# A change to a kernel

A Trainium2 kernel in Tile. Each change is traced through the code before it is run; then its result is given, and at the end why.

## The inputs

The reference program's inputs, by name, type and shape:

~~~text
x: float32 [16, 128, 256]
ctx_2048: float32 [16, 128, 256]
mask_BxS2_bk0: bool [16, 128]
L0_xattn_wq: float32 [256, 256]
L0_xattn_bq: float32 [256]
L0_xattn_wkv: float32 [512, 256]
L0_xattn_bkv: float32 [512]
L0_xattn_wp: float32 [256, 256]
L0_xattn_bp: float32 [256]
L0_ffn_attn_norm_w: float32 [256]
L0_ffn_q_w: float32 [2048, 256]
L0_ffn_k_w: float32 [512, 256]
L0_ffn_v_w: float32 [512, 256]
L0_ffn_o_w: float32 [256, 2048]
L0_ffn_q_norm_w: float32 [128]
L0_ffn_k_norm_w: float32 [128]
L0_ffn_ffn_norm_w: float32 [256]
L0_ffn_gate_w: float32 [8, 256]
L0_ffn_wg: float32 [8, 176, 256]
L0_ffn_wu: float32 [8, 176, 256]
L0_ffn_wd: float32 [8, 256, 176]
L1_ffn_w_gate: float32 [1024, 256]
L1_ffn_w_up: float32 [1024, 256]
L1_ffn_w_down: float32 [256, 1024]
L1_ffn_subln_weight: float32 [1024]
L2_xattn_q_w: float32 [256, 256]
L2_xattn_q_b: float32 [256]
L2_xattn_k_w: float32 [256, 256]
L2_xattn_k_b: float32 [256]
L2_xattn_v_w: float32 [256, 256]
L2_xattn_v_b: float32 [256]
L2_xattn_k_img_w: float32 [256, 256]
L2_xattn_k_img_b: float32 [256]
L2_xattn_v_img_w: float32 [256, 256]
L2_xattn_v_img_b: float32 [256]
L2_xattn_o_w: float32 [256, 256]
L2_xattn_o_b: float32 [256]
L2_xattn_norm_q_w: float32 [256]
L2_xattn_norm_k_w: float32 [256]
L2_xattn_norm_k_img_w: float32 [256]
L2_ffn_A: float32 [64, 16, 256]
L2_ffn_B: float32 [64, 256, 16]
L2_ffn_W: float32 [256, 256]
L2_ffn_bias: float32 [256]
L3_xattn_Wq: float32 [256, 256]
L3_xattn_bq: float32 [256]
L3_xattn_Wkv: float32 [256, 512]
L3_xattn_bkv: float32 [512]
L3_xattn_Wp: float32 [256, 256]
L3_xattn_bp: float32 [256]
L3_ffn_gate_w: float32 [8, 256]
L3_ffn_expert_gate: float32 [8, 176, 256]
L3_ffn_expert_up: float32 [8, 176, 256]
L3_ffn_expert_down: float32 [8, 256, 176]
L3_ffn_shared_gate: float32 [352, 256]
L3_ffn_shared_up: float32 [352, 256]
L3_ffn_shared_down: float32 [256, 352]
~~~

## The kernel

This version passes the check below. Parts that the changes do not touch are left out, as marked.

~~~python
from contextlib import contextmanager
import numpy as np
import concourse.bacc as bacc
import concourse.bass as bass
import concourse.tile as tile
from concourse import mybir
from concourse.bass_utils import run_bass_kernel_spmd
from concourse.masks import make_identity
F32 = mybir.dt.float32
BF16 = mybir.dt.bfloat16
F16 = mybir.dt.float16
I16 = mybir.dt.int16
U8 = mybir.dt.uint8
U32 = mybir.dt.uint32
AF = mybir.ActivationFunctionType
ALU = mybir.AluOpType
AX = mybir.AxisListType
PSUM = bass.MemoryType.PSUM
P = 128
NT = 16
D = 256
NH = 16
T = NT * P
MAGIC = 12582912.0
LN255 = 5.541263545158426
NEG = -1e30
class Net:
    def __init__(self, tc, pools, ins, out):
        self.tc, self.nc, self.i, self.out = tc, tc.nc, ins, out
        self.const, self.small = pools
        self.small0 = self.small
        self.ps = self.tag = None
        self.setup()
    def setup(self):
        nc, i = self.nc, self.i
        c = self.const
        self.ident = c.tile([P, P], F32, name="ident")
        make_identity(nc, self.ident)
        self.identb = c.tile([P, P], BF16, name="identb")
        nc.vector.tensor_copy(self.identb, self.ident)
        self.mhalf = c.tile([P, NH], F32, name="mhalf")
        nc.gpsimd.memset(self.mhalf, -0.5)
        self.unmagic = c.tile([P, 1], F32, name="unmagic")
        nc.gpsimd.memset(self.unmagic, -MAGIC)
        self.ones = c.tile([P, P], F32, name="ones")
        nc.gpsimd.memset(self.ones, 1.0)
        self.hmask = c.tile([P, 8], F32, name="hmask")
# ... lines 48 to 52 left out
        self.iota = c.tile([P, 64], F32, name="iota")
        nc.gpsimd.iota(self.iota, pattern=[[1, 64]], base=0, channel_multiplier=0,
                       allow_small_or_imprecise_dtypes=True)
        self.causal = c.tile([P, P], F32, name="causal")
# ... lines 57 to 59 left out
        self.x = [c.tile([P, D], F32, name=f"x{t}", tag=f"x{t}") for t in range(NT)]
        self.ctxT = c.tile([P, 2, T], F32, name="ctxT")
    def load_x(self):
        for t in range(NT):
            self.nc.sync.dma_start(self.x[t], self.i["x"][t])
            if t % 4 == 1:
                g = t // 4
                self.nc.sync.dma_start(
                    self.ctxT[:, :, g * 512:(g + 1) * 512],
                    self.i["ctxT"][:, g * 512:(g + 1) * 512].rearrange("(c p) t -> p c t", p=P))
    def load(self, name, shape, tag, pattern=None, dtype=F32, pool=None, src=None, **kw):
        t = (pool or self.w).tile(shape, dtype, name=f"w_{name}", tag=tag)
        a = self.i[name] if src is None else src
        self.nc.sync.dma_start(t, a.rearrange(pattern, **kw) if pattern else a)
        return t
    def rows(self, name, tag, cols=None):
        a = self.i[name]
        if cols is not None:
            a = a[cols]
        n = a.shape[0]
        t = self.w.tile([P, n], F32, name=f"r_{name}", tag=tag)
        self.nc.sync.dma_start(t, a.partition_broadcast(P))
        return t
    def cols(self, name, tag):
        n = self.i[name].shape[0] // P
        t = self.w.tile([P, n], F32, name=f"c_{name}", tag=tag)
        self.nc.sync.dma_start(t, self.i[name].rearrange("(c p) -> p c", p=P))
        return t
    @contextmanager
    def stream(self, name, bufs=2, small=3, tag=None):
        with (self.tc.tile_pool(name=name, bufs=bufs) as pool,
              self.tc.tile_pool(name=f"{name}_s", bufs=small) as sm):
            yield pool, sm, tag or name
    def side_by_side(self, starts):
        running, step = [], 0
        while running or any(k >= step for k in starts):
            running += [(st, make(self.enter(st))) for st, make in starts.get(step, ())]
            still = []
            for st, gen in running:
                self.enter(st)
                try:
                    next(gen)
                    still.append((st, gen))
                except StopIteration:
                    pass
            running, step = still, step + 1
    def run_all(self, gen):
        for _ in gen:
            pass
    def enter(self, stream):
        pool, self.small, self.tag = stream
        return pool
    def s(self, n=1, name="sm", dtype=F32):
        return self.small.tile([P, n], dtype, name=name, tag=f"{name}{n}")
    @contextmanager
    def psum(self, **bufs):
        with self.tc.tile_pool(name="psum", bufs=1, space=PSUM) as self.ps:
            self.bufs = bufs
            yield
            self.ps = None
    def bank(self, shape, tag, name, dtype=F32):
        return self.ps.tile(shape, dtype, name=name, tag=tag, bufs=self.bufs[tag])
    def mm(self, shape, name="mm", dtype=F32):
        return self.bank(shape, self.tag or "mm", name, dtype)
    def tp(self, shape, name="tp", dtype=F32):
        return self.bank(shape, self.tag or ("tp" if "tp" in self.bufs else "mm"), name, dtype)
    def sc(self, shape, name="sc", dtype=F32):
        return self.bank(shape, "sc", name, dtype)
    def rpow(self, out, in_, scale, eps):
        nc = self.nc
        n = out.shape[-1]
        v = self.s(n, "rp")
        nc.gpsimd.tensor_scalar(v, in_, scale, eps, ALU.mult, ALU.add)
        nc.gpsimd.tensor_tensor(out, v, self.mhalf[:, :n], ALU.pow)
    def layernorm(self, t, pool):
        nc = self.nc
        st = self.small.tile([P, 6], F32, name="ln_st", tag="ln_st")
        nc.vector.bn_stats(st, self.x[t])
        mv = self.small.tile([P, 2], F32, name="ln_mv", tag="ln_mv")
        nc.vector.bn_aggr(mv, st)
        r = self.s(1, "ln_r")
        self.rpow(r, mv[:, 1:2], 1.0, 1e-5)
        h = pool.tile([P, D], F32, name="ln_h", tag="ln_h")
        nc.vector.tensor_scalar(h, self.x[t], mv[:, 0:1], r, ALU.subtract, ALU.mult)
        return h
    def sumsq(self, in_, pool, n=D, junk=None):
        if junk is None:
            junk = pool.tile([P, n], F32, name="sq_junk", tag="sq_junk")
        ss = self.s(1, "ss")
        self.nc.scalar.activation(junk, in_, AF.Square, accum_out=ss)
        return ss
    def transposed(self, src, n, pool, name, scale=None, shift=None, dtype=F32, tag=None, bufs=None, act=False):
        nc = self.nc
        out = pool.tile([P, n, P], dtype, name=name, tag=tag or name, **({"bufs": bufs} if bufs else {}))
        for j0 in range(0, n, 4):
            m = min(4, n - j0)
            ps = self.tp([P, m, P])
            for j in range(m):
                nc.tensor.transpose(ps[:, j, :], src[:, (j0 + j) * P:(j0 + j + 1) * P], self.ident)
            if act and scale is not None:
                for j in range(m):
                    nc.scalar.activation(out[:, j0 + j, :], ps[:, j, :], AF.Identity,
                                         scale=scale[:, j0 + j:j0 + j + 1])
            elif act and shift is not None:
                nc.scalar.activation(out[:, j0:j0 + m, :], ps, AF.Identity, bias=self.unmagic)
            elif act:
                nc.scalar.copy(out[:, j0:j0 + m, :], ps)
            elif scale is not None:
                for j in range(m):
                    nc.vector.tensor_scalar(out[:, j0 + j, :], ps[:, j, :],
                                            scale[:, j0 + j:j0 + j + 1], None, ALU.mult)
            elif shift is not None:
                nc.vector.tensor_scalar(out[:, j0:j0 + m, :], ps, shift, None, ALU.add)
            elif (j0 // 4) % 2 == 0:
                nc.scalar.copy(out[:, j0:j0 + m, :], ps)
            else:
                nc.vector.tensor_copy(out[:, j0:j0 + m, :], ps)
        return out
    def matmul_acc(self, ps, pairs):
        n = len(pairs)
        for j, (a, b) in enumerate(pairs):
            self.nc.tensor.matmul(ps, a, b, start=(j == 0), stop=(j == n - 1))
    def quant(self, src, n, pool, name, floor=1e-8, act=False):
        nc = self.nc
        am = self.s(1, "am")
        nc.vector.tensor_reduce(am, src, AX.X, ALU.max, apply_absolute_value=True)
        sc = self.s(1, "qs")
        nc.vector.tensor_scalar(sc, am, 1.0 / 127.0, floor, ALU.mult, ALU.max)
        r = self.s(1, "qr")
        nc.vector.reciprocal(r, sc)
        v = pool.tile([P, n], F32, name="qv", tag=f"qv{n}")
        nc.vector.tensor_scalar(v, src, r, MAGIC, ALU.mult, ALU.add)
        return sc, self.transposed(v, n // P, pool, name, shift=-MAGIC, dtype=BF16, act=act)
    def attention(self, qT, kT, v, scale, pool, per_row=False):
        nc = self.nc
        av = self.bank([P, NH, 17], "av", "av")
        for g in range(4):
            oc, hs = g // 2, slice(4 * (g % 2), 4 * (g % 2) + 4)
            kx = pool.tile([P, 4, P], F32, name="kx", tag="kx", bufs=2)
            nc.gpsimd.tensor_tensor(kx, kT[oc].unsqueeze(1).to_broadcast([P, 4, P]),
                                    self.hmask[:, hs].unsqueeze(2).to_broadcast([P, 4, P]), ALU.mult)
            ps = self.mm([P, 4, P], "scores")
            nc.tensor.matmul(ps, qT[:, oc, :], kx, start=True, stop=True)
            mx = self.s(4, "mx")
            nc.vector.tensor_reduce(mx, ps, AX.X, ALU.max, negate=per_row)
            p = pool.tile([P, 4, P], F32, name="p", tag="p", bufs=2)
            if per_row:
                nc.vector.tensor_scalar(mx, mx, scale, None, ALU.mult)
                for h in range(4):
                    nc.scalar.activation(p[:, h, :], ps[:, h, :], AF.Exp, bias=mx[:, h:h + 1], scale=scale)
            else:
                nc.vector.tensor_tensor(p, ps, mx.unsqueeze(2).to_broadcast([P, 4, P]), ALU.subtract)
                nc.scalar.activation(p, p, AF.Exp, scale=scale)
            yield
            pT = self.transposed(p.rearrange("p h k -> p (h k)"), 4, pool, "pT", bufs=1 if per_row else 2)
            for h in range(4):
                nc.tensor.matmul(av[:, 4 * g + h, :], pT[:, h, :], v[:, 4 * g + h, :], start=True, stop=True)
        rz = self.s(NH, "rz")
        nc.vector.reciprocal(rz, av[:, :, 16])
        o = pool.tile([P, NH, 16], F32, name="o", tag="o")
        nc.vector.tensor_tensor(o, av[:, :, 0:16], rz.unsqueeze(2).to_broadcast([P, NH, 16]), ALU.mult)
        return o.rearrange("p h d -> p (h d)")
    def values(self, ps, bias, pool):
        v = pool.tile([P, NH, 17], F32, name="v", tag="v", bufs=2)
        self.nc.gpsimd.memset(v[:, :, 16:17], 1.0)
        self.nc.vector.tensor_tensor(v[:, :, 0:16], ps.rearrange("p (h d) -> p h d", d=16),
                                     bias.rearrange("p (h d) -> p h d", d=16), ALU.add)
        return v
    def quant_weight(self, name, pool, tag):
        nc = self.nc
        w = self.load(name, [P, 2, D], "x1", "(c p) i -> p c i", p=P)
        am = self.s(2, "wam")
        nc.vector.tensor_reduce(am, w, AX.X, ALU.max, apply_absolute_value=True)
        s = self.s(2, "ws")
        nc.vector.tensor_scalar(s, am, 1.0 / 127.0, 1e-8, ALU.mult, ALU.max)
        r = self.s(2, "wr")
        nc.vector.reciprocal(r, s)
        v = pool.tile([P, 2, D], F32, name="wv", tag="wv")
        wT = self.w.tile([P, 2, D], BF16, name=f"{name}T", tag=f"{tag}T")
        sb = self.w.tile([P, D], F32, name=f"{name}s", tag=f"{tag}s")
        bc = pool.tile([P, 2, P], F32, name="wbc", tag="wbc")
        ps = self.tp([P, 2, D], "wtp")
        pb = self.mm([P, D], "wsb")
        for oc in range(2):
            nc.vector.tensor_scalar(v[:, oc, :], w[:, oc, :], r[:, oc:oc + 1], MAGIC, ALU.mult, ALU.add)
            for ic in range(2):
                nc.tensor.transpose(ps[:, ic, oc * P:(oc + 1) * P], v[:, oc, ic * P:(ic + 1) * P], self.ident)
            nc.vector.tensor_scalar(bc[:, oc, :], self.ones, s[:, oc:oc + 1], None, ALU.mult)
            nc.tensor.matmul(pb[:, oc * P:(oc + 1) * P], bc[:, oc, :], self.ident, start=True, stop=True)
        nc.vector.tensor_scalar(wT, ps, -MAGIC, None, ALU.add)
        nc.vector.tensor_copy(sb, pb)
        return wT, sb
    def l0_xattn_weights(self):
        w = {}
        with self.tc.tile_pool(name="l0x_q", bufs=1) as pool:
            w["q"], w["sq"] = self.quant_weight("L0_xattn_wq", pool, "l0q")
            w["p"], w["sp"] = self.quant_weight("L0_xattn_wp", pool, "l0p")
        w["kv"] = self.load("L0_xattn_wkvT", [P, 2, 512], "x2", "(c p) o -> p c o", p=P)
        w["bq"], w["bp"] = self.rows("L0_xattn_bq", "b0"), self.rows("L0_xattn_bp", "b1")
        w["bv"] = self.rows("L0_xattn_bkv", "b2", slice(D, 2 * D))
        w["bk"] = self.cols("L0_xattn_bkv", "bc0")
        return w
    def l0_xattn(self, t, w, pool):
        nc = self.nc
        ctx = [self.ctxT[:, ic, t * P:(t + 1) * P] for ic in range(2)]
        ps = self.mm([P, 2, P], "kT")
        for oc in range(2):
            self.matmul_acc(ps[:, oc, :], [(w["kv"][:, ic, oc * P:(oc + 1) * P], ctx[ic]) for ic in range(2)])
        kT = pool.tile([P, 2, P], F32, name="kT", tag="kT", bufs=2)
        for oc in range(2):
            nc.scalar.activation(kT[:, oc, :], ps[:, oc, :], AF.Identity, bias=w["bk"][:, oc:oc + 1])
        ps = self.mm([P, D])
        self.matmul_acc(ps, [(ctx[ic], w["kv"][:, ic, D:]) for ic in range(2)])
        v = self.values(ps, w["bv"], pool)
        h = self.layernorm(t, pool)
        sx, hT = self.quant(h, D, pool, "hT")
        yield
        ps = self.mm([P, D])
        self.matmul_acc(ps, [(hT[:, ic, :], w["q"][:, ic, :]) for ic in range(2)])
        q = pool.tile([P, D], F32, name="q", tag="q")
        nc.vector.scalar_tensor_tensor(q, ps, sx, w["sq"], ALU.mult, ALU.mult)
        nc.gpsimd.tensor_tensor(q, q, w["bq"], ALU.add)
        qT = self.transposed(q, 2, pool, "qT")
        yield
        o = yield from self.attention(qT, [kT[:, oc, :] for oc in range(2)], v, 0.25, pool)
        so, oT = self.quant(o, D, pool, "oT")
        ps = self.mm([P, D])
        self.matmul_acc(ps, [(oT[:, ic, :], w["p"][:, ic, :]) for ic in range(2)])
        y = pool.tile([P, D], F32, name="y", tag="q")
        nc.vector.scalar_tensor_tensor(y, ps, so, w["sp"], ALU.mult, ALU.mult)
        nc.gpsimd.tensor_tensor(self.x[t], self.x[t], w["bp"], ALU.add)
        nc.gpsimd.tensor_tensor(self.x[t], self.x[t], y, ALU.add)
    def moe_weights(self, layer, ne):
        n, tail = divmod(ne * 176, P)
        wgu = self.load(f"{layer}_wgu", [P, 2, ne, 352], "mgu", "(c p) (e n) -> p c e n", p=P, n=352)
        wd = self.w.tile([P, n + (tail > 0), D], F32, name=f"w_{layer}_wd", tag="md")
        src = self.i[f"{layer}_wd"]
        self.nc.sync.dma_start(wd[:, :n, :], src[:n * P].rearrange("(c p) d -> p c d", p=P))
        if tail:
            self.nc.sync.dma_start(wd[:tail, n, :], src[n * P:])
        gate = self.load(f"{layer}_gateT", [P, 2, 8], "gate", "(c p) e -> p c e", p=P)
        return gate, wgu, wd
    def moe(self, hT, weights, ne, eps, pool, abufs=2):
        nc = self.nc
        gate, wgu, wd = weights
        inner = 176
        width = ne * inner
        ps = self.mm([P, 8], "logits")
        self.matmul_acc(ps, [(hT[:, ic, :], gate[:, ic, :]) for ic in range(2)])
        nm = self.s(1, "nm")
        nc.vector.tensor_reduce(nm, ps, AX.X, ALU.max, negate=True)
        p, z = self.s(8, "gp"), self.s(1, "gz")
        nc.scalar.activation(p, ps, AF.Exp, bias=nm, accum_out=z)
        rz = self.s(1, "grz")
        nc.vector.reciprocal(rz, z)
        nc.vector.tensor_scalar(p, p, rz, None, ALU.mult)
        top = self.s(8, "gtop")
        nc.vector.max(top, p)
        idx = self.s(8, "gidx", U32)
        nc.vector.max_index(idx, top, p)
        fidx = self.s(2, "gfidx")
        nc.vector.tensor_copy(fidx, idx[:, :2])
        den, w = self.s(1, "gden"), self.s(2, "gw")
        nc.vector.tensor_scalar(den, top[:, 0:1], top[:, 1:2], eps, ALU.add, ALU.add)
        nc.vector.reciprocal(den, den)
        nc.vector.tensor_scalar(w, top[:, :2], den, 0.5, ALU.mult, ALU.mult)
        comb, one = pool.tile([P, ne], F32, name="comb", tag="comb"), self.s(8, "gone")
        nc.vector.tensor_scalar(comb[:, :8], self.iota[:, :8], fidx[:, 0:1], w[:, 0:1], ALU.is_equal, ALU.mult)
        nc.vector.tensor_scalar(one, self.iota[:, :8], fidx[:, 1:2], w[:, 1:2], ALU.is_equal, ALU.mult)
        nc.vector.tensor_tensor(comb[:, :8], comb[:, :8], one, ALU.add)
        if ne > 8:
            nc.gpsimd.memset(comb[:, 8:], 0.5)
        n, tail = divmod(width, P)
        act = pool.tile([P, (n + (tail > 0)) * P], F32, name="act", tag="act", bufs=abufs)
        if tail:
            nc.gpsimd.memset(act[:, width:], 0.0)
        for e in range(ne):
            if e % 2 == 0:
                yield
            gu = self.mm([P, 2 * inner], "gu")
            self.matmul_acc(gu, [(hT[:, ic, :], wgu[:, ic, e, :]) for ic in range(2)])
            a = pool.tile([P, inner], F32, name="ma", tag="ma")
            nc.scalar.activation(a, gu[:, :inner], AF.Tanh, scale=0.5)
            nc.vector.scalar_tensor_tensor(a, a, 1.0, gu[:, :inner], ALU.add, ALU.mult)
            nc.vector.scalar_tensor_tensor(act[:, e * inner:(e + 1) * inner], a, comb[:, e:e + 1], gu[:, inner:],
                                           ALU.mult, ALU.mult)
        yield
        aT = self.transposed(act, n + (tail > 0), pool, "actT", bufs=abufs)
        out = self.mm([P, D], "moe")
        pairs = [(aT[:, c, :], wd[:, c, :]) for c in range(n)]
        if tail:
            pairs.append((aT[:tail, n, :], wd[:tail, n, :]))
        self.matmul_acc(out, pairs)
        return out
    def l0_ffn_weights(self, pool):
        nc, w = self.nc, {}
        w["q"] = self.load("L0_ffn_qT", [P, 2, 2048], "wa", "(c p) n -> p c n", p=P)
        w["kv"] = self.load("L0_ffn_kvT", [P, 2, 1024], "wc", "(c p) n -> p c n", p=P)
        w["o"] = self.load("L0_ffn_oT", [P, 16, D], "wb", "(c p) n -> p c n", p=P)
        w["an"], w["fn"] = self.cols("L0_ffn_attn_norm_w", "bc1"), self.cols("L0_ffn_ffn_norm_w", "bc2")
        qn, kn = self.rows("L0_ffn_q_norm_w", "b3"), self.rows("L0_ffn_k_norm_w", "b4")
        cs = self.load("rope", [P, 2, 64], "rope", pool=pool)
        ct, st = (pool.tile([P, 2, P], F32, name=n, tag=n) for n in ("ct", "st"))
        for j, n in enumerate((qn, kn)):
            for a in range(2):
                lo, hi = slice(64 * a, 64 * a + 64), slice(64 * (1 - a), 64 * (1 - a) + 64)
                nc.gpsimd.tensor_tensor(ct[:, j, lo], n[:, lo], cs[:, 0, :], ALU.mult)
                nc.gpsimd.tensor_tensor(st[:, j, lo], n[:, hi], cs[:, 1, :], ALU.mult)
        nc.gpsimd.tensor_scalar(st[:, :, :64], st[:, :, :64], -1.0, None, ALU.mult)
        w["ct"], w["st"] = ct, st
        w["moe"] = self.moe_weights("L0_ffn", 8)
        return w
    def rotated(self, ps, w, j, pool):
        nc = self.nc
        x = ps.rearrange("p (h d) -> p h d", d=P)
        rot = pool.tile([P, 4, P], F32, name="rot", tag="rot")
        nc.scalar.activation(rot, x, AF.Square)
        s, n = self.s(4, "s4"), self.s(4, "n4")
        nc.vector.tensor_reduce(s, rot, AX.X, ALU.add)
        self.rpow(n, s, 1.0 / P, 1e-6)
        r = pool.tile([P, 4, P], F32, name="r", tag="r")
        rot = pool.tile([P, 4, P], F32, name="rot", tag="rot")
        ct, st = (w[c][:, j, :].unsqueeze(1).to_broadcast([P, 4, P]) for c in ("ct", "st"))
        nc.vector.tensor_tensor(r, x, ct, ALU.mult)
        nc.vector.tensor_tensor(rot[:, :, :64], x[:, :, 64:], st[:, :, :64], ALU.mult)
        nc.vector.tensor_tensor(rot[:, :, 64:], x[:, :, :64], st[:, :, 64:], ALU.mult)
        nc.gpsimd.tensor_tensor(r, r, rot, ALU.add)
        return r, n
    def l0_keys(self, t, w, tiles, pool):
        nc = self.nc
        h = self.layernorm(t, pool)
        hn = pool.tile([P, D], F32, name="hn", tag="hn")
        ss, n = self.sumsq(h, pool, junk=hn), self.s(1, "n")
        self.rpow(n, ss, 1.0 / D, 1e-6)
        nc.vector.tensor_scalar(hn, h, n, None, ALU.mult)
        hT = self.transposed(hn, 2, pool, "hT", scale=w["an"])
        yield
        ps = self.bank([P, 512], "aq", "k")
        self.matmul_acc(ps, [(hT[:, c, :], w["kv"][:, c, :512]) for c in range(2)])
        r, n = self.rotated(ps, w, 1, pool)
        nc.gpsimd.tensor_tensor(r, r, n.unsqueeze(2).to_broadcast([P, 4, P]), ALU.mult)
        ps = self.bank([P, 512], "aq", "v")
        self.matmul_acc(ps, [(hT[:, c, :], w["kv"][:, c, 512:]) for c in range(2)])
        v = pool.tile([P, 512], F32, name="v", tag="v")
        nc.scalar.copy(v, ps)
        yield
        kT = self.transposed(r.rearrange("p h d -> p (h d)"), 4, pool, "kT")
        tiles[t] = h, hT, kT, v
    def l0_group(self, t, g, w, tiles, pool):
        nc = self.nc
        h, hT, kT, v = tiles[t]
        ps = self.bank([P, 512], "aq", "q")
        self.matmul_acc(ps, [(hT[:, c, :], w["q"][:, c, g * 512:(g + 1) * 512]) for c in range(2)])
        r, n = self.rotated(ps, w, 0, pool)
        qs, nb, z, rz = self.s(4, "qs"), self.s(4, "nb"), self.s(4, "z"), self.s(4, "rz")
        nc.gpsimd.tensor_scalar(qs, n, P ** -0.5, None, ALU.mult)
        qT = self.transposed(r.rearrange("p h d -> p (h d)"), 4, pool, "qT")
        yield
        ps = self.bank([P, 4, P], "as", "scores")
        for j in range(4):
            nc.tensor.matmul(ps[:, j, :], qT[:, j, :], kT[:, g, :], start=True, stop=True)
        s = pool.tile([P, 4, P], F32, name="s", tag="s")
        nc.vector.tensor_tensor(s, ps, self.causal.unsqueeze(1).to_broadcast([P, 4, P]), ALU.add)
        nc.vector.tensor_reduce(nb, s, AX.X, ALU.max, negate=True)
        nc.vector.tensor_tensor(nb, nb, qs, ALU.mult)
        for j in range(4):
            nc.scalar.activation(s[:, j, :], s[:, j, :], AF.Exp, bias=nb[:, j:j + 1],
                                 scale=qs[:, j:j + 1], accum_out=z[:, j:j + 1])
        nc.vector.reciprocal(rz, z)
        nc.gpsimd.tensor_tensor(s, s, rz.unsqueeze(2).to_broadcast([P, 4, P]), ALU.mult)
        yield
        pT = self.transposed(s.rearrange("p h k -> p (h k)"), 4, pool, "pT")
        ps = self.mm([P, 4, P], "oT")
        nc.tensor.matmul(ps, v[:, g * P:(g + 1) * P], pT, start=True, stop=True)
        oT = pool.tile([P, 4, P], F32, name="oT", tag="oT", bufs=1)
        nc.scalar.copy(oT, ps)
        if g == 0:
            tiles["proj"] = self.bank([P, D], "ap", "oproj")
        proj = tiles["proj"]
        for j in range(4):
            c = 4 * g + j
            nc.tensor.matmul(proj, oT[:, j, :], w["o"][:, c, :], start=(c == 0), stop=(c == 15))
        if g == 3:
            hid = tiles["hid", t] = pool.tile([P, D], F32, name="hid", tag="hid")
            nc.vector.tensor_tensor(hid, proj, h, ALU.add)
            nc.gpsimd.tensor_tensor(self.x[t], self.x[t], hid, ALU.add)
    def l0_moe(self, t, w, tiles, pool):
        nc = self.nc
        hid = tiles["hid", t]
        hn = pool.tile([P, D], F32, name="hn", tag="hn")
        ss, n = self.sumsq(hid, pool, junk=hn), self.s(1, "n")
        self.rpow(n, ss, 1.0 / D, 1e-6)
        nc.vector.tensor_scalar(hn, hid, n, None, ALU.mult)
        hT = self.transposed(hn, 2, pool, "hT", scale=w["fn"])
        out = yield from self.moe(hT, w["moe"], 8, 1e-9, pool, 1)
        nc.vector.tensor_tensor(self.x[t], out, self.x[t], ALU.add)
    @contextmanager
    def l0_weights(self, pool):
        self.tag = "x"
        yield self.l0_xattn_weights(), self.l0_ffn_weights(pool)
    def l0(self):
        with self.tc.tile_pool(name="l0w", bufs=1) as wp, self.psum(x=1, av=1, aq=1, a=1, **{"as": 1}, ap=1, m=2), self.l0_weights(wp) as (wx, wf), (
                self.stream("x", bufs=1, small=2)) as sx, self.stream("a") as sa, self.stream("m", small=2) as sm:
            tiles = {}
            starts = {}
            for t in range(NT):
                starts.setdefault(4 * t, []).append((sx, lambda p, t=t: self.l0_xattn(t, wx, p)))
                starts.setdefault(4 * t + 8, []).append((sa, lambda p, t=t: self.l0_keys(t, wf, tiles, p)))
                for g in range(4):
                    starts.setdefault(4 * t + 11 + g, []).append(
                        (sa, lambda p, t=t, g=g: self.l0_group(t, g, wf, tiles, p)))
                starts.setdefault(4 * t + 17, []).append((sm, lambda p, t=t: self.l0_moe(t, wf, tiles, p)))
            self.side_by_side(starts)
        self.tag, self.small = None, self.small0
    def l1_xattn(self, t, pool):
        nc = self.nc
        ctx = pool.tile([P, D], F32, name="ctx", tag="ctx", bufs=2)
        nc.sync.dma_start(ctx, self.i["ctx"][t])
        mask = pool.tile([P, P], U8, name="mask", tag="mask", bufs=2)
        nc.sync.dma_start(mask, self.i["mask"][t].partition_broadcast(P))
        m, neg = (pool.tile([P, P], F32, name=n, tag=n) for n in ("m", "neg"))
        nc.gpsimd.tensor_copy(m, mask)
        nc.gpsimd.tensor_scalar(neg, m, -1.0, -NEG, ALU.add, ALU.mult)
        valid = self.s(1, "valid")
        nc.vector.tensor_reduce(valid, m, AX.X, ALU.max)
        h = self.layernorm(t, pool)
        hT = self.transposed(h, 2, pool, "hT")
        yield
        ps = self.mm([P, P], "scores")
        self.matmul_acc(ps, [(hT[:, c, :], self.ctxT[:, c, t * P:(t + 1) * P]) for c in range(2)])
        s = pool.tile([P, P], F32, name="s", tag="s")
        nc.vector.scalar_tensor_tensor(s, ps, D ** -0.5, neg, ALU.mult, ALU.add)
        nm, z, rz = self.s(1, "nm"), self.s(1, "z"), self.s(1, "rz")
        nc.vector.tensor_reduce(nm, s, AX.X, ALU.max, negate=True)
        nc.scalar.activation(s, s, AF.Exp, bias=nm, accum_out=z)
        nc.vector.reciprocal(rz, z)
        nc.vector.tensor_tensor(rz, rz, valid, ALU.mult)
        yield
        pT = self.transposed(s, 1, pool, "pT")
        ps = self.mm([P, D], "read")
        nc.tensor.matmul(ps, pT[:, 0, :], ctx, start=True, stop=True)
        nc.vector.scalar_tensor_tensor(self.x[t], ps, rz, self.x[t], ALU.mult, ALU.add)
    W1 = 1024
    def l1_ffn_weights(self):
        nc, W = self.nc, self.W1
        w = {"subln": self.rows("L1_ffn_subln_weight", "subln")}
        with self.tc.tile_pool(name="l1r", bufs=1) as pool:
            raw = [self.load("L1_ffn_gateT", [P, 2, W], "ra", "(c p) n -> p c n", p=P, pool=pool),
                   self.load("L1_ffn_upT", [P, 2, W], "rb", "(c p) n -> p c n", p=P, pool=pool),
                   self.load("L1_ffn_downT", [P, 8, D], "rc", "(c p) n -> p c n", p=P, pool=pool)]
            sums = self.s(3, "wsum")
            for j, r in enumerate(raw):
                nc.vector.tensor_reduce(sums[:, j:j + 1], r, AX.XY, ALU.add, apply_absolute_value=True)
            ps = self.mm([P, 3], "wtot")
            nc.tensor.matmul(ps, self.ones, sums, start=True, stop=True)
            mean = w["mean"] = self.w.tile([P, 3], F32, name="wmean", tag="wmean")
            nc.vector.tensor_scalar(mean, ps, 1.0 / (W * D), 1e-5, ALU.mult, ALU.max)
            r = self.s(3, "wr")
            nc.vector.reciprocal(r, mean)
            for j, (n, v) in enumerate(zip(("gate", "up", "down"), raw)):
                eng = nc.gpsimd if j == 1 else nc.vector
                w[n] = self.w.tile(list(v.shape), BF16, name=f"tern{j}", tag=f"tern{j}")
                eng.tensor_scalar(v, v, r[:, j:j + 1], 1.0, ALU.mult, ALU.min)
                eng.tensor_scalar(v, v, -1.0, MAGIC, ALU.max, ALU.add)
                nc.scalar.activation(w[n], v, AF.Identity, bias=self.unmagic)
        return w
    def l1_ffn(self, t, w, pool):
        nc, W, mean = self.nc, self.W1, w["mean"]
        h = self.layernorm(t, pool)
        sx, hT = self.quant(h, D, pool, "hT", 1e-5 / 127.0, act=True)
        cg, cu = self.s(1, "cg"), self.s(1, "cu")
        nc.vector.tensor_scalar(cg, sx, mean[:, 0:1], None, ALU.mult)
        nc.vector.tensor_scalar(cu, sx, mean[:, 1:2], None, ALU.mult)
        yield
        a = pool.tile([P, W], F32, name="a", tag="a")
        ss = self.s(2, "ss")
        for j, n in enumerate(range(0, W, 512)):
            gate, up = self.bank([P, 512], "w", "gate"), self.bank([P, 512], "w", "up")
            for ps, m in ((gate, w["gate"]), (up, w["up"])):
                self.matmul_acc(ps, [(hT[:, c, :], m[:, c, n:n + 512]) for c in range(2)])
            r = pool.tile([P, 512], F32, name="relu", tag="relu")
            nc.scalar.activation(r, gate, AF.Relu, scale=cg)
            nc.scalar.activation(r, r, AF.Square)
            nc.vector.scalar_tensor_tensor(a[:, n:n + 512], up, cu, r, ALU.mult, ALU.mult)
            junk = pool.tile([P, 512], BF16, name="junk", tag="junk")
            nc.scalar.activation(junk, a[:, n:n + 512], AF.Square, accum_out=ss[:, j:j + 1])
            nc.gpsimd.tensor_tensor(a[:, n:n + 512], a[:, n:n + 512], w["subln"][:, n:n + 512], ALU.mult)
        yield
        sm, n = self.s(1, "sm"), self.s(1, "n")
        nc.vector.tensor_reduce(sm, ss, AX.X, ALU.add)
# ... lines 550 to 557 left out
        nc.vector.tensor_scalar(a, a, r, MAGIC, ALU.mult, ALU.add)
        yield
        aT = self.transposed(a, 8, pool, "aT", shift=-MAGIC, dtype=BF16, act=True)
        ps = self.mm([P, D], "down")
        self.matmul_acc(ps, [(aT[:, c, :], w["down"][:, c, :]) for c in range(8)])
        nc.vector.scalar_tensor_tensor(self.x[t], ps, cd, self.x[t], ALU.mult, ALU.add)
    def l2_xattn_weights(self):
        w = {n: self.load(f"L2_xattn_{n}T", [P, 2, k * D], f"x2{n}", "(c p) n -> p c n", p=P)
             for n, k in (("q", 1), ("kv", 2), ("o", 1))}
        for n, b in (("qb", "q"), ("kb", "k_img"), ("vb", "v_img"), ("ob", "o")):
            w[n] = self.rows(f"L2_xattn_{b}_b", f"x2{n}")
        w["qn"], w["kn"] = self.cols("L2_xattn_norm_q_w", "x2qn"), self.cols("L2_xattn_norm_k_img_w", "x2kn")
        return w
    def l2_xattn(self, t, w, pool):
        nc = self.nc
# ... lines 573 to 575 left out
        k = pool.tile([P, D], F32, name="k", tag="k")
# ... lines 577 to 580 left out
        h = self.layernorm(t, pool)
        yield
        hT = self.transposed(h, 2, pool, "hT")
        ps = self.mm([P, D], "q")
        self.matmul_acc(ps, [(hT[:, c, :], w["q"][:, c, :]) for c in range(2)])
        q = pool.tile([P, D], F32, name="q", tag="q")
# ... lines 587 to 590 left out
        nc.gpsimd.tensor_scalar(qs, qs, 0.25, None, ALU.mult)
        yield
        qT = self.transposed(q, 2, pool, "qT", scale=w["qn"], act=True)
        o = yield from self.attention(qT, [kT[:, c, :] for c in range(2)], v, qs, pool, True)
        oT = self.transposed(o, 2, pool, "oT")
        ps = self.mm([P, D], "out")
# ... lines 597 to 600 left out
    def l2_ffn_weights(self):
        return {"a": self.load("L2_ffn_AT", [P, 2, self.A2 * self.R2], "f2a", "(c p) n -> p c n", p=P),
                "b": self.load("L2_ffn_B", [P, 8, D], "f2b", "(c p) n -> p c n", p=P),
                "w": self.load("L2_ffn_WT", [P, 2, D], "f2w", "(c p) n -> p c n", p=P),
                "bias": self.rows("L2_ffn_bias", "f2bias")}
    def l2_ffn(self, t, w, pool):
        nc = self.nc
        A, R, K, H = self.A2, self.R2, 4, 32
# ... lines 609 to 611 left out
        nc.gpsimd.tensor_tensor(self.x[t], self.x[t], w["bias"], ALU.add)
        yield
        ss = self.s(A, "ss")
        vecs = []
        for j, a in enumerate(halves):
# ... lines 617 to 620 left out
            sq = pool.tile([P, H, R], F32, name="sq", tag="sq", bufs=2)
# ... lines 622 to 629 left out
        for k in range(1, K):
            nc.vector.scalar_tensor_tensor(routes, self.iota, fidx[:, k:k + 1], routes, ALU.is_equal, ALU.add)
        yield
        rb = routes.unsqueeze(2).to_broadcast([P, A, R])
        z = pool.tile([P, A, R], F32, name="z", tag="z")
# ... lines 635 to 639 left out
        nc.gpsimd.tensor_tensor(z, rb, v.unsqueeze(1).to_broadcast([P, A, R]), ALU.mult)
        yield
        zT = self.transposed(z.rearrange("p a r -> p (a r)"), 8, pool, "zT", act=True)
        ps = self.mm([P, D], "out")
# ... lines 644 to 646 left out
    def quant_heads(self, src, pool):
        nc = self.nc
        v = src.rearrange("p (h d) -> p h d", d=16)
        am, sc, r = self.s(NH, "ham"), self.s(NH, "hs"), self.s(NH, "hr")
        nc.vector.tensor_reduce(am, v, AX.X, ALU.max, apply_absolute_value=True)
        nc.vector.tensor_scalar(sc, am, 1.0 / 127.0, 1e-8, ALU.mult, ALU.max)
        nc.vector.reciprocal(r, sc)
        nc.gpsimd.tensor_tensor(v, v, r.unsqueeze(2).to_broadcast([P, NH, 16]), ALU.mult)
        nc.gpsimd.tensor_scalar(src, src, MAGIC, None, ALU.add)
        return v, sc
    def transposed_heads(self, src, out):
        ps = self.tp([P, 8, P], "htp", BF16)
        for j in range(8):
            self.nc.tensor.transpose(ps[:, j, :], src[:, 2 * j:2 * j + 2, :].rearrange("p h d -> p (h d)"), self.identb)
        self.nc.scalar.copy(out, ps)
    def l3_weights(self):
        w = {n: self.load(f"L3_xattn_{k}", [P, 2, D], f"x3{n}", "(c p) n -> p c n", p=P)
             for n, k in (("q", "Wq"), ("o", "Wp"))}
        w["qb"], w["ob"] = self.rows("L3_xattn_bq", "x3qb"), self.rows("L3_xattn_bp", "x3ob")
        w["k"] = [self.w.tile([P, 8, T // 2], BF16, name=f"kst{j}", tag=f"kst{j}") for j in range(2)]
        w["v"] = self.w.tile([P, NT, D], BF16, name="v_int", tag="v_int")
        w["sv"] = self.w.tile([P, 2], F32, name="sv", tag="sv")
        return w
    def l3_kv_weights(self):
        return {"kv": self.load("L3_xattn_Wkv", [P, 2, 2 * D], "x3kv", "(c p) n -> p c n", p=P),
                "kb": self.rows("L3_xattn_bkv", "x3kb", slice(0, D)), "vb": self.cols("L3_xattn_bkv", "x3vb")}
    def l3_keys(self, t, w, w3, pool):
# ... lines 674 to 676 left out
        k = pool.tile([P, D], F32, name="k", tag="k")
        nc.vector.tensor_tensor(k, ps, w["kb"], ALU.add)
        kh, sk = self.quant_heads(k, pool)
        nc.gpsimd.tensor_scalar(k, k, -MAGIC, None, ALU.add)
        yield
        nc.gpsimd.tensor_tensor(kh, kh, sk.unsqueeze(2).to_broadcast([P, NH, 16]), ALU.mult)
        parts = pool.tile([P, NH, 64], BF16, name="parts", tag="parts")
        nc.gpsimd.memset(parts[:, :, 48:], 0.0)
        for j in range(3):
            nc.vector.tensor_copy(parts[:, :, 16 * j:16 * j + 16], kh)
            if j < 2:
                nc.vector.tensor_tensor(kh, kh, parts[:, :, 16 * j:16 * j + 16], ALU.subtract)
        yield
        a, b = divmod(t * P, T // 2)
        self.transposed_heads(parts, w3["k"][a][:, :, b:b + P])
    def l3_values(self, w, w3, pool):
        nc = self.nc
        am, r, am1 = self.s(8, "vam"), self.s(2, "vr"), self.s(2, "vam1")
        def piece(oc, n):
            ps = self.mm([P, 512], "vT")
            self.matmul_acc(ps, [(w["kv"][:, c, D + oc * P:D + (oc + 1) * P], self.ctxT[:, c, n:n + 512])
                                 for c in range(2)])
            vT = pool.tile([P, 512], F32, name="vT", tag="vT")
            nc.scalar.activation(vT, ps, AF.Identity, bias=w["vb"][:, 2 + oc:3 + oc])
            return vT
        for j in range(8):
            vT = piece(j // 4, 512 * (j % 4))
            nc.vector.tensor_reduce(am[:, j:j + 1], vT, AX.X, ALU.max, apply_absolute_value=True)
            yield
        nc.vector.tensor_reduce(am1, am.rearrange("p (o n) -> p o n", o=2), AX.X, ALU.max)
        nc.vector.tensor_scalar(w3["sv"], am1, 1.0 / 127.0, 1e-8, ALU.mult, ALU.max)
        nc.vector.reciprocal(r, w3["sv"])
        for j in range(8):
# ... lines 710 to 712 left out
            vi = pool.tile([P, 4, P], BF16, name="vi", tag="vi")
            nc.gpsimd.tensor_scalar(vi.rearrange("p j t -> p (j t)"), vT, -MAGIC, None, ALU.add)
            yield
            ps = self.tp([P, 4, P], "vtp", BF16)
            for i in range(4):
                nc.tensor.transpose(ps[:, i, :], vi[:, i, :], self.identb)
            nc.scalar.copy(w3["v"][:, t:t + 4, oc * P:(oc + 1) * P], ps)
    def middle(self, w3):
        with (self.tc.tile_pool(name="w1", bufs=1) as self.w, self.psum(e=1, w=3, x=2, av=1, f=1)):
# ... lines 722 to 738 left out
    def l3_xattn(self, w3):
        nc, tc = self.nc, self.tc
        qw, ow, qb, ob, kst, v, sv = (w3[n] for n in ("q", "o", "qb", "ob", "k", "v", "sv"))
        LAG = 4
        E = mybir.EngineType
        with (tc.tile_pool(name="l3x", bufs=2) as pool, tc.tile_pool(name="l3p", bufs=3) as pp,
              tc.tile_pool(name="l3t", bufs=LAG + 1) as tp):
            st = {}
            def norm(t):
                s = self.small.tile([P, 6], F32, name="ln_st", tag="ln_st")
                nc.vector.bn_stats(s, self.x[t])
                mv = self.small.tile([P, 2], F32, name="ln_mv", tag="ln_mv")
                nc.vector.bn_aggr(mv, s)
                r = self.s(1, "ln_r")
                self.rpow(r, mv[:, 1:2], 1.0, 1e-5)
                st["mv"], st["r"] = mv, r
            def norm_apply(t):
                st["h"] = pool.tile([P, D], F32, name="ln_h", tag="ln_h")
                nc.vector.tensor_scalar(st["h"], self.x[t], st["mv"][:, 0:1], st["r"], ALU.subtract, ALU.mult)
            def turn_h(t):
                st["hT"] = self.transposed(st["h"], 2, pool, "hT")
            def project_q(t):
                st["q"] = self.mm([P, D], "q")
                self.matmul_acc(st["q"], [(st["hT"][:, c, :], qw[:, c, :]) for c in range(2)])
            def bias_q(t):
                q = pool.tile([P, D], F32, name="q", tag="q")
# ... lines 765 to 774 left out
                qi = pool.tile([P, NH, 64], BF16, name="qi", tag="qi")
# ... lines 776 to 779 left out
            def turn_q(t):
                st["qT", t] = pool.tile([P, 8, P], BF16, name="qT", tag="qT")
                self.transposed_heads(st["qi"], st["qT", t])
            def divide(t):
                rz, z = self.s(NH, "rz"), st.pop(("z", t))
                nc.vector.tensor_reduce(rz, z, AX.X, ALU.add)
                nc.vector.reciprocal(rz, rz)
                nc.vector.tensor_scalar(rz, rz, 2.0 ** 24, None, ALU.mult)
                st["o"] = pool.tile([P, NH, 16], F32, name="o", tag="o")
                nc.vector.tensor_tensor(st["o"], st.pop(("av", t)), rz.unsqueeze(2).to_broadcast([P, NH, 16]), ALU.mult)
                nc.gpsimd.tensor_tensor(self.x[t], self.x[t], ob, ALU.add)
            def turn_o(t):
                ps = st["oTp"] = self.mm([P, 2, P], "oTp")
                o = st["o"].rearrange("p h d -> p (h d)")
                for c in range(2):
                    nc.tensor.transpose(ps[:, c, :], o[:, c * P:(c + 1) * P], self.ident)
            def scale_o(t):
                st["oT"] = pool.tile([P, 2, P], F32, name="oT", tag="oT")
                for c in range(2):
                    nc.vector.tensor_scalar(st["oT"][:, c, :], st["oTp"][:, c, :], sv[:, c:c + 1], None, ALU.mult)
            def project_o(t):
                st["out"] = self.mm([P, D], "out")
                self.matmul_acc(st["out"], [(st["oT"][:, c, :], ow[:, c, :]) for c in range(2)])
            def residual(t):
                nc.vector.tensor_tensor(self.x[t], st["out"], self.x[t], ALU.add)
            def scores(u, q):
                t, hd = divmod(u, NH)
                j, rows = hd // 2, slice(64 * (hd % 2), 64 * (hd % 2) + 64)
                ps = st["s", u, q] = self.bank([P, 512], "piece", "piece")
                nc.tensor.matmul(ps, st["qT", t][rows, j, :], kst[q // 2][rows, j, 512 * (q % 2):512 * (q % 2) + 512],
                                 start=True, stop=True)
            def peak(u, q):
                if q == 0:
                    st["nm", u] = self.s(4, "nm")
                nc.vector.tensor_reduce(st["nm", u][:, q:q + 1], st["s", u, q], AX.X, ALU.max, negate=True)
            def exponentials(u):
                t, hd = divmod(u, NH)
                if hd == 0:
                    st["z", t] = pool.tile([P, NH, 4], F32, name="z", tag="z")
# ... lines 819 to 821 left out
                p = pp.tile([P, T], I16, name="p", tag="p")
# ... lines 823 to 825 left out
                pT = st["pT", u] = tp.tile([P, NT, P], I16, name="pT", tag="pT")
                nc.sync.dma_start_transpose(pT, p)
            def values(u):
                t, hd = divmod(u, NH)
                if hd == 0:
                    st["av", t] = self.bank([P, NH, 16], "av", "av")
                pb = st.pop(("pT", u)).bitcast(F16)
                for c in range(NT):
                    nc.tensor.matmul(st["av", t][:, hd, :], pb[:, c, :], v[:, c, hd * 16:(hd + 1) * 16],
                                     start=(c == 0), stop=(c == NT - 1))
            next_tile = {0: norm, 1: norm_apply, 2: turn_h, 3: project_q, 4: bias_q, 10: turn_q}
            last_tile = {LAG: divide, LAG + 1: turn_o, LAG + 2: scale_o, LAG + 3: project_o, LAG + 4: residual}
            N = NT * NH
            with tc.manual_schedule(engines={E.PE, E.DVE, E.Activation, E.Pool, E.SP}):
# ... lines 840 to 845 left out
                for u in range(N + NH):
# ... lines 847 to 854 left out
                    if u + 1 < N:
                        for q in range(2):
                            scores(u + 1, q)
                    if t + 1 < NT and hd in next_tile:
                        next_tile[hd](t + 1)
                    if t > 0 and hd in last_tile:
                        last_tile[hd](t - 1)
                    if u + 1 < N:
                        for q in range(2):
                            peak(u + 1, q)
    def l3_ffn(self):
        moe_w = self.moe_weights("L3_ffn", 10)
        with self.psum(m=8), self.stream("m") as st:
            pool = self.enter(st)
            def tile(t):
                h = self.layernorm(t, pool)
                hT = self.transposed(h, 2, pool, "hT")
                out = yield from self.moe(hT, moe_w, 10, 1e-20, pool)
                self.nc.vector.tensor_tensor(self.x[t], out, self.x[t], ALU.add)
                self.nc.sync.dma_start(self.out[t], self.x[t])
            self.side_by_side({5 * t: [(st, lambda p, t=t: tile(t))] for t in range(NT)})
        self.tag, self.small = None, self.small0
    def run(self):
        self.load_x()
        with self.tc.tile_pool(name="w0", bufs=1) as self.w:
            self.l0()
        with self.tc.tile_pool(name="w3", bufs=1) as self.w:
            w3 = self.l3_weights()
            self.middle(w3)
            with self.psum(mm=1, av=1, piece=6):
                self.l3_xattn(w3)
        with self.tc.tile_pool(name="w4", bufs=1) as self.w:
            self.l3_ffn()
def build(tc, ins, out):
    with (
        tc.tile_pool(name="const", bufs=1) as const,
        tc.tile_pool(name="small", bufs=3) as small,
    ):
        Net(tc, (const, small), ins, out).run()
def layouts(a):
# ... lines 895 to 929 left out
    d["L3_ffn_wd"] = np.concatenate([f["L3_ffn_expert_down"].transpose(0, 2, 1).reshape(-1, D),
                                     f["L3_ffn_shared_down"].T], axis=0)
    return {k: np.ascontiguousarray(v) for k, v in d.items()}
def kernel(**inputs):
    arrays = layouts(inputs)
    nc = bacc.Bacc("TRN2", target_bir_lowering=False, num_devices=1)
    ins = {
        k: nc.dram_tensor(f"in_{k}", a.shape, mybir.dt.from_np(a.dtype), kind="ExternalInput").ap()
        for k, a in arrays.items()
    }
    out = nc.dram_tensor("out", (NT, P, D), F32, kind="ExternalOutput").ap()
    with tile.TileContext(nc) as tc:
        build(tc, ins, out)
    r = run_bass_kernel_spmd(nc, [{f"in_{k}": a for k, a in arrays.items()}], core_ids=[0])
    return r.results[0]["out"]
~~~

## The check

Each version is built for the chip and then run in the instruction-level simulator with its race detector on. The run must end, and the outputs must be finite and agree with the reference within bounds. A version can fail by a data race, a semaphore race, a deadlock, NaN or inf, wrong values, a read of memory that it has not written, or a refusal by the build. The simulator fills memory that was never written with NaN and refuses most reads of bytes that still belong to an earlier tile. Tile gives a tile its slot at its first write; tiles of one tag take their slots in the order in which the code first writes them, while other ready work may be reordered; a deadlock over slots is found when the kernel is built.

## Change 1, to the kernel above

~~~diff
--- before.py
+++ after.py
@@ -193,7 +193,7 @@
     def attention(self, qT, kT, v, scale, pool, per_row=False):
         nc = self.nc
         av = self.bank([P, NH, 17], "av", "av")
-        for g in range(4):
+        def group(g):
             oc, hs = g // 2, slice(4 * (g % 2), 4 * (g % 2) + 4)
             kx = pool.tile([P, 4, P], F32, name="kx", tag="kx", bufs=2)
             nc.gpsimd.tensor_tensor(kx, kT[oc].unsqueeze(1).to_broadcast([P, 4, P]),
@@ -210,10 +210,18 @@
             else:
                 nc.vector.tensor_tensor(p, ps, mx.unsqueeze(2).to_broadcast([P, 4, P]), ALU.subtract)
                 nc.scalar.activation(p, p, AF.Exp, scale=scale)
+            return p
+        p = group(0)
+        for g in range(4):
             yield
-            pT = self.transposed(p.rearrange("p h k -> p (h k)"), 4, pool, "pT", bufs=1 if per_row else 2)
+            last = p
+            if per_row and g < 3:
+                p = group(g + 1)
+            pT = self.transposed(last.rearrange("p h k -> p (h k)"), 4, pool, "pT", bufs=1 if per_row else 2)
             for h in range(4):
                 nc.tensor.matmul(av[:, 4 * g + h, :], pT[:, h, :], v[:, 4 * g + h, :], start=True, stop=True)
+            if not per_row and g < 3:
+                p = group(g + 1)
         rz = self.s(NH, "rz")
         nc.vector.reciprocal(rz, av[:, :, 16])
         o = pool.tile([P, NH, 16], F32, name="o", tag="o")
@@ -279,13 +287,13 @@
         q = pool.tile([P, D], F32, name="q", tag="q")
         nc.vector.scalar_tensor_tensor(q, ps, sx, w["sq"], ALU.mult, ALU.mult)
         nc.gpsimd.tensor_tensor(q, q, w["bq"], ALU.add)
+        yield
         qT = self.transposed(q, 2, pool, "qT")
-        yield
         o = yield from self.attention(qT, [kT[:, oc, :] for oc in range(2)], v, 0.25, pool)
         so, oT = self.quant(o, D, pool, "oT")
         ps = self.mm([P, D])
         self.matmul_acc(ps, [(oT[:, ic, :], w["p"][:, ic, :]) for ic in range(2)])
-        y = pool.tile([P, D], F32, name="y", tag="q")
+        y = pool.tile([P, D], F32, name="y", tag="y")
         nc.vector.scalar_tensor_tensor(y, ps, so, w["sp"], ALU.mult, ALU.mult)
         nc.gpsimd.tensor_tensor(self.x[t], self.x[t], w["bp"], ALU.add)
         nc.gpsimd.tensor_tensor(self.x[t], self.x[t], y, ALU.add)
@@ -413,8 +421,8 @@
         r, n = self.rotated(ps, w, 0, pool)
         qs, nb, z, rz = self.s(4, "qs"), self.s(4, "nb"), self.s(4, "z"), self.s(4, "rz")
         nc.gpsimd.tensor_scalar(qs, n, P ** -0.5, None, ALU.mult)
+        yield
         qT = self.transposed(r.rearrange("p h d -> p (h d)"), 4, pool, "qT")
-        yield
         ps = self.bank([P, 4, P], "as", "scores")
         for j in range(4):
             nc.tensor.matmul(ps[:, j, :], qT[:, j, :], kT[:, g, :], start=True, stop=True)
~~~

### Trace

1. The diff, hunk by hunk.
   - `attention`: the body up to the exponentials becomes `group(g)`, returning `p`. `group(0)` runs before the loop. Each trip yields, then for `per_row` runs `group(g + 1)` ahead of the pT transposes, otherwise after the value matmuls. Tags kx, p, pT, mx; banks x and av.
   - `l0_xattn`: a yield moves from after `qT` to before it.
   - `l0_xattn`: `y` leaves tag "q" for a new tag "y" (one slot, 1024 bytes).
   - `l0_group`: a yield moves from after `qT` to before it. Tags r, qT; bank a.

2. Generator form. `group` holds no yield, so it is a plain call; its `p` is its own local, and the outer `p` is bound by the returns. Yields in `attention`: four before, four now. For g=0 `last` is group 0's tile; for g=3 no group follows and `last` is group 3's. Every p is transposed once, into heads 4g..4g+3.

3. Non-per_row order. Old: group 0, yield, pT0, av heads 0-3, group 1, yield. New: group 0, yield, `last = p`, pT0, av, `group(1)`, yield. The sequences are identical, through group 3 and pT3. Bank x has one slot in l0: scores are read by `tensor_reduce` and the subtract inside `group`, before the next `tp` tile is first written.

4. Per_row order. In the segment for g=0: `group(1)` writes p1 while p0 awaits its transposes. p has `bufs=2`, so both fit. For g=1, `group(2)` needs p0's slot, whose readers were written one segment earlier. pT has one slot; the matmuls reading pT0 precede the write of pT1. Scores and pT banks come from x=2 in `middle`, each drained in its own stretch.

5. Can two l2 tiles overlap so that three p tiles are needed? The starts are in the omitted `middle` lines. Counting visible yields, group 0 is in segment 2, first av write in segment 3, last av read in segment 6. With `av=1`, the next tile's av write must follow that read in code order, which the base code also needs, so tiles are at least 3 segments apart. At 3 apart: tile t in segment 5 writes p3 and reads p2; tile t+1 then writes its p0 into p2's slot. Next step t reads p3 first, then t+1 writes p1 there. No later reader blocks an earlier writer.

6. l0_xattn q across the yield. Tile t starts at step 4t. At step 4t+5 tile t+1 writes q; at 4t+6 tile t, older in `running`, runs segment 6 and writes y, then tile t+1 reads q in its transposes. If y still used tag "q" with one slot, y would wait on a read written after it. The new tag keeps y out of that slot. Tile t+1's q is read in step 4t+6, tile t+2's is written at 4t+9.

7. qT (one slot) in l0: tile t's last read is group 3 at 4t+5; tile t+1 writes at 4t+6. kT and v have two slots and unchanged segments. `sx` is read in segment 1, as before.

8. l0_group's r, two slots. Step 4t+13 order: group 0 seg 2, group 1 seg 1 (reads its r), keys of t+1 (writes r), group 2 seg 0 (writes r). At 4t+14: keys reads its r, group 2 reads its r, then group 3 writes. At most two live, readers first. Group 0 of t+1 starts at 4t+15, after group 3 seg 1 reads r. Old and new both yield twice, so hid and `l0_moe` at 4t+17 stay put. `qs` is written in seg 0 and read in seg 1 as before; bank a is drained after each transpose batch.

9. Space in l0, bytes per partition. Const 34944 (printed tiles); w0 89248; l0w 2560; stream x with y 23680; stream a 38912; stream m 16832: 206176. Small pools, at 32-byte padding, add about 4700, giving about 210900. The Trainium skill's SBUF page puts usable space near 208 KiB, 212992. About 2 KiB remain; omitted setup lines may hold a little more.

10. New operands: none changes engine, shape or memory; y is a VectorE output read by GpSimd in SBUF, allowed as before.

11. Weighing: no slot cycle, unwritten read or misplaced head was found. The riskiest access is q held across the yield beside y, closed by `tag="y"`; second is the tight but fitting space. A pass is forecast.

Verdict before the run: it passes the check (chance of passing: 88 in 100).

### Result

The version passed the check. It also gave the right result on a Trainium2 chip.

## Why change 1 passed

A near version deadlocked:

~~~text
DeadlockException: Deadlock detected!
Tile kx_490 (needed by I-491, InstTensorTensor from kernel.py::199) is waiting for a slot of tag 'kx' (without tag= or offset=, a tile's tag is its name) of pool 'x' (bufs=2); all of that tag's slots are held by kx_450, kx_470.
Tile v_807 (needed by I-808, InstMemset from kernel.py::232) is waiting for a slot of tag 'v' (without tag= or offset=, a tile's tag is its name) of pool 'x' (bufs=2); all of that tag's slots are held by v_357, v_534.
Tile tp_445 (needed by I-446, InstMatmult from kernel.py::158) is waiting for a slot of tag 'x' of pool 'psum' (bufs=1); all of that tag's slots are held by mm_437.
[cut]
~~~

From that version to this one:

~~~diff
--- before.py
+++ after.py
@@ -294,5 +294,5 @@
         ps = self.mm([P, D])
         self.matmul_acc(ps, [(oT[:, ic, :], w["p"][:, ic, :]) for ic in range(2)])
-        y = pool.tile([P, D], F32, name="y", tag="q")
+        y = pool.tile([P, D], F32, name="y", tag="y")
         nc.vector.scalar_tensor_tensor(y, ps, so, w["sp"], ALU.mult, ALU.mult)
         nc.gpsimd.tensor_tensor(self.x[t], self.x[t], w["bp"], ALU.add)
~~~

The riskiest point is `q`, now held across the `yield` in `l0_xattn`. By the code, stream `x` has `bufs=1` and tiles start four steps apart. Tile t+1 writes `q` at step 4t+5 and reads it in `transposed` at 4t+6. The older tile t runs first in that step and writes `y`. With `tag="q"`, `y` needs the slot that `q` holds. With `tag="y"` it has its own.

The transposes cannot simply run early. Their `tp` tile takes the single bank of tag `x`, after tile t's projection `mm` tile, which is freed only once `y` has been computed from it. The near version closes that cycle: `y` waits for `q`, `q` for its transposes, those for the bank, and the bank for `y`.

The message prints the bank leg: `tp_445` waits for tag 'x', held by `mm_437`. The numbering likely makes `mm_437` tile 0's projection and `tp_445` tile 1's `qT` bank. The `y` and `q` leg is not in the part printed; the `kx` and `v` waits are likely consequences.

The rule is the stated Tile one: slots go in code order of first write. In the earlier passing kernel `q` was written and read in one segment, which made the shared tag safe.

The trace in hindsight. The forecast was right. Step 6 decided it, with the true orders 4t+5, 4t+6 and 4t+9. Step 6 gave only the slot half: "y would wait on a read written after it". The single bank `x`, held by tile t's projection, is what stops that read from running early. Steps 4 and 5 rest partly on left-out lines, both for `l2_xattn` using the printed `x=2` banks and for its count of segments, and step 9 left `setup` partly open. Its 206176 bytes recount correctly. The pass settles that the space fits and that the `per_row` overlap builds without deadlock; the reported chip run also gave the right result.

To carry over. When a `yield` moves between a tile's write and its last read under `side_by_side`, list the other tiles of its tag that the older stream writes at that step, and check which single PSUM bank the delayed read needs first.
